# Chebyshev graph convolution, layer norm and a dynamics step over blocked adjacency

A Trainium2 kernel in raw Bass, and a series of changes to it. Each change is traced through the code, then its result is given.

The kernel walks an nb by nb grid of 512 by 512 adjacency blocks in four sweeps, DOWN over the whole grid and UP2, DOWN3 and LAST over triangles of it; every engine but sync follows the generator `rows`. The sync engine streams off-diagonal blocks into the four slots of a_ring; diagonal blocks go to the two places of a_diag. The scalar engine rounds each block, in LAST its first half, to a_high, the vector engine forms a_low, and the scalar and gpsimd engines stage the stationary tiles for the tensor engine, which accumulates in two alternating PSUM banks of acc. Most rows are turned by the tensor engine, and worked on and closed by the vector engine, during the row after, and DOWN3 and LAST end in a mean removal and normalisation. Counting semaphores, with targets held in per-engine registers, order all of this.

## The inputs

The reference program's inputs, by name, type and shape:

~~~text
x: float32 [8192, 64]
adj: float32 [8192, 8192]
L0_gnn_weights: float32 [4, 64, 64]
L0_gnn_bias: float32 [64]
L1_gnn_t: float32 [1]
~~~

## The kernel

This version passes the check below.

~~~python
from contextlib import ExitStack
import concourse.bass as bass
from concourse import mybir
P = 128
ALU = mybir.AluOpType
F32 = mybir.dt.float32
F32R = mybir.dt.float32r
ACT = mybir.ActivationFunctionType
AX_X = mybir.AxisListType.X
SLOTS = 4
CUT = (0, 6, 9, 9)
TURN, STEPS = 2, (1, 0, 3, 3)
SHORT = 4
SPREAD = 3
OWED_STEPS = STEPS[3]
EPS = 1e-5
F_CONST, B_CONST, R_CONST = 1.0, 0.1, 0.01
DOWN, UP2, DOWN3, LAST = range(4)
NOW = (0, 1, 0, 1)
DIAGONAL = (DOWN, DOWN3)
SPLIT_HALVES = (2, 2, 2, 1)
ORDER = ((0, 1, 2, 3),) * 3 + ((2, 3, 0, 1),)
class Row:
    def __init__(self, sweep, r, n, before, store=None):
        self.sweep, self.r, self.n, self.before = sweep, r, n, before
        self.store = store
        self.postpone, self.owed = False, None
        self.diagonal = sweep in DIAGONAL
        latest = n if isinstance(n, int) else CUT[sweep]
        if sweep != LAST:
            latest = max(0, latest - 1)
        steps = STEPS[before[0]] if before else 0
        turn = 1 if sweep != LAST and latest < SHORT else TURN
        self.turn_at = min(turn, latest)
        self.work_at = tuple(min(turn + 1 + k, latest) for k in range(steps))
        self.close_at = min(turn + 1 + steps, latest)
        self.use_at = min(self.close_at + 1, latest) if sweep != LAST else self.close_at
        self.keep_at = self.use_at if before and sweep != LAST and self.close_at != self.use_at else None
        urgent = sweep != LAST and self.close_at == latest and isinstance(n, int) and n > 0
        self.round_first = urgent or (sweep == LAST and isinstance(n, int) and n < CUT[LAST])
        self.diagonal_at = latest if urgent and sweep == DOWN3 else None
        self.split_first = urgent and sweep == UP2
def rows(eng, nb):
    yield Row(DOWN, 0, nb - 1, None)
    with eng.Fori(1, nb) as r:
        yield Row(DOWN, r, nb - 1, (DOWN, r - 1))
    before = (DOWN, nb - 1)
    for n in range(CUT[UP2]):
        yield Row(UP2, nb - 1 - n, n, before)
        before = (UP2, nb - 1 - n)
    with eng.Fori(CUT[UP2], nb) as n:
        yield Row(UP2, (nb - 1) - n, n, (UP2, nb - n))
    before = (UP2, 0)
    for n in range(CUT[DOWN3]):
        yield Row(DOWN3, n, n, before)
        before = (DOWN3, n)
    with eng.Fori(CUT[DOWN3], nb - 1) as n:
        yield Row(DOWN3, n, n, (DOWN3, n - 1))
    yield Row(DOWN3, nb - 1, nb - 1, (DOWN3, nb - 2))
    before, store, owed = (DOWN3, nb - 1), None, None
    for index, r in enumerate(last_head(nb) + [SPREAD]):
        row = Row(LAST, r, (nb - 1) - r, before, store)
        row.owed = owed
        if row.n < SPREAD:
            row.postpone, row.work_at, row.close_at = True, (), None
        owed = (before, store, 3 * nb + index) if row.postpone else None
        yield row
        store = before[1] if before[0] == LAST else None
        before = (LAST, r)
    yield Row(LAST, SPREAD + 1, (nb - 2) - SPREAD, (LAST, SPREAD), store)
    with eng.Fori(SPREAD + 2, nb - CUT[LAST]) as r:
        yield Row(LAST, r, (nb - 1) - r, (LAST, r - 1), r - 2)
    for n in range(CUT[LAST] - 1, SPREAD - 1, -1):
        yield Row(LAST, nb - 1 - n, n, (LAST, nb - 2 - n), nb - 3 - n)
def last_head(nb):
    return [r for k in range(SPREAD) for r in (k, nb - 1 - k)]
def blocks(eng, row):
    first = max(2, row.use_at + 1)
    if isinstance(row.n, int) and row.n <= first:
        yield from range(max(row.n, row.use_at + 1))
        return
    yield from range(first)
    with eng.Fori(first, row.n) as k:
        yield k
def at(k, position):
    return isinstance(k, int) and isinstance(position, int) and k == position
def column(row, k, nb):
    if row.sweep == DOWN:
        return (row.r + 1 + k) % nb
    if row.sweep == UP2:
        return (nb - 1) - k
    if row.sweep == DOWN3:
        return k
    return row.r + 1 + k
class Count:
    def __init__(self, eng, name, top, start=0):
        self.eng, self.top = eng, top
        self.reg = eng.alloc_register(name)
        eng.reg_mov(self.reg, start)
    def value(self):
        return self.eng.snap(self.reg, min_val=0, max_val=self.top)
    def add(self, by=1):
        self.eng.reg_add(self.reg, self.reg, by)
def chebyshev_program(nc: bass.Bass, a_blocks, x_rows, x_cols, weights, bias, out):
    nb, _, _, _, wide = a_blocks.shape
    tiles = wide // P
    half = tiles // 2
    feat = x_cols.shape[0]
    off_diagonal = nb * (nb - 1)
    assert feat == 64 and wide == 512 and (off_diagonal // 2) % SLOTS == 0
    before_last = off_diagonal * 2 + 2 * nb
    many = 4 * nb * nb * tiles
    last_row = nb - 1 - SPREAD
    with ExitStack() as ctx:
        def sb(name, shape, dtype=F32):
            return ctx.enter_context(nc.sbuf_tensor(name, shape, dtype))
        def psum(name, shape):
            return ctx.enter_context(nc.psum_tensor(name, shape, F32))
        def sem(name):
            return ctx.enter_context(nc.semaphore(name))
        a_ring = sb("a_ring", [P, SLOTS, tiles * wide])
        a_diag = sb("a_diag", [P, 2, tiles * wide])
        a_high = sb("a_high", [P, 2, tiles * wide], F32R)
        a_low = sb("a_low", [P, 2, tiles * wide], F32R)
        operand = sb("operand", [P, nb, tiles, 2, 2, feat], F32R)
        staged = sb("staged", [P, tiles, 2, 2 * feat], F32R)
        staged_again = sb("staged_again", [P, tiles, 2, feat])
        staged_last = sb("staged_last", [P, half, 2, feat])
        cols = sb("cols", [P, nb, wide])
        natural = sb("natural", [P, nb, tiles, feat])
        turn_in = sb("turn_in", [P, wide])
        zero = sb("zero", [P, P])
        bias_all = sb("bias_all", [P, feat])
        turn_w = sb("turn_w", [P, 4, P])
        h = sb("h", [P, tiles, feat])
        sq = sb("sq", [P, tiles, feat])
        stat = sb("stat", [P, 2, tiles])
        eps = sb("eps", [P, 1])
        acc = psum("acc", [P, 2, wide])
        turned = psum("turned", [P, tiles, P])
        s_x = [sem(f"s_x{c}") for c in range(4)]
        s_const = sem("s_const")
        s_ident = sem("s_ident")
        s_opinit = sem("s_opinit")
        s_slot = [sem(f"s_slot{i}") for i in range(SLOTS)]
        s_landed = sem("s_landed")
        s_diag = sem("s_diag")
        s_high = sem("s_high")
        s_low = sem("s_low")
        s_high_d = sem("s_high_d")
        s_low_d = sem("s_low_d")
        s_staged_a = sem("s_staged_a")
        s_staged_p = sem("s_staged_p")
        s_tile = sem("s_tile")
        s_again_in = sem("s_again_in")
        s_again = sem("s_again")
        s_zeroed = sem("s_zeroed")
        s_turnin = sem("s_turnin")
        s_turned = sem("s_turned")
        s_result = sem("s_result")
        s_bank = sem("s_bank")
        s_var = sem("s_var")
        s_std = sem("s_std")
        s_out = sem("s_out")
        def staging(sweep, col, t):
            if sweep == LAST:
                return (staged[:, t, 0].rearrange("p (a f) -> p a f", a=2),
                        operand[:, col, t, :, NOW[LAST], :])
            return (staged[:, t].rearrange("p a f -> p (a f)"),
                    operand[:, col, t].rearrange("p a s f -> p (a s f)"))
        block = ctx.enter_context(nc.Block())
        @block.sync
        def _(sp):
            quads = Count(sp, "quads", many)
            former = Count(sp, "former", many)
            former_last = Count(sp, "former_last", many)
            row_at, col_at, edge = (sp.alloc_register(name) for name in ("row_at", "col_at", "edge"))
            sp.reg_mov(row_at, 0)
            sp.reg_mov(col_at, 1)
            def step(sweep):
                if sweep == DOWN:
                    sp.reg_add(col_at, col_at, 1)
                    sp.reg_alu(col_at, col_at, nb, op=ALU.mod)
                    sp.reg_alu(edge, col_at, row_at, op=ALU.is_equal)
                    sp.reg_add(row_at, row_at, edge)
                    sp.reg_add(col_at, col_at, edge)
                    sp.reg_add(col_at, col_at, edge)
                    sp.reg_alu(col_at, col_at, nb, op=ALU.mod)
                elif sweep == UP2:
                    sp.reg_alu(col_at, col_at, 1, op=ALU.subtract)
                    sp.reg_alu(edge, col_at, row_at, op=ALU.is_equal)
                    sp.reg_alu(row_at, row_at, edge, op=ALU.subtract)
                    sp.reg_alu(row_at, row_at, 0, op=ALU.max)
                    sp.reg_alu(edge, edge, nb, op=ALU.mult)
                    sp.reg_alu(col_at, col_at, edge, op=ALU.max)
                    sp.reg_alu(col_at, col_at, nb - 1, op=ALU.min)
                elif sweep == DOWN3:
                    sp.reg_add(col_at, col_at, 1)
                    sp.reg_alu(edge, col_at, row_at, op=ALU.is_equal)
                    sp.reg_add(row_at, row_at, edge)
                    sp.reg_alu(edge, edge, -nb, op=ALU.mult)
                    sp.reg_add(col_at, col_at, edge)
                    sp.reg_alu(col_at, col_at, 0, op=ALU.max)
                else:
                    sp.reg_add(col_at, col_at, 1)
                    sp.reg_alu(edge, col_at, nb, op=ALU.is_equal)
                    sp.reg_add(row_at, row_at, edge)
                    sp.reg_alu(col_at, col_at, nb, op=ALU.mod)
                    sp.reg_alu(edge, edge, row_at, op=ALU.mult)
                    sp.reg_add(col_at, col_at, edge)
                    sp.reg_alu(edge, edge, 1, op=ALU.min)
                    sp.reg_add(col_at, col_at, edge)
            def quad(sweep, first=False, by_tensor=False, places=None):
                q, f = quads.value(), (former_last if by_tensor else former).value()
                for s in range(SLOTS):
                    if not first or s == SLOTS - 1:
                        oldest = (s + 1) % SLOTS
                        sp.wait_ge(s_slot[oldest], 16 * (q if oldest else q + 1))
                        sp.sem_inc(s_landed, 1)
                    if by_tensor:
                        sp.wait_ge(s_tile, f * (SLOTS * tiles) + ((before_last + s) * tiles + half + 1))
                    elif not first:
                        sp.wait_ge(s_low, f * (SLOTS * 2) + (s + 1) * 2)
                    if places:
                        r, c = places[s]
                    else:
                        r = sp.snap(row_at, min_val=0, max_val=nb - 1)
                        c = sp.snap(col_at, min_val=0, max_val=nb - 1)
                    sp.dma_start(a_ring[:, s, :],
                                 a_blocks[r, c].rearrange("p t i -> p (t i)")).then_inc(s_slot[s], 16)
                    if not places:
                        step(sweep)
                quads.add()
                if by_tensor:
                    former_last.add()
                elif not first:
                    former.add()
            quad(DOWN, first=True)
            with sp.Fori(1, off_diagonal // SLOTS) as _q:
                quad(DOWN)
            triangle = off_diagonal // 2 // SLOTS
            for sweep, start in ((UP2, (nb - 2, nb - 1)), (DOWN3, (1, 0))):
                sp.reg_mov(row_at, start[0])
                sp.reg_mov(col_at, start[1])
                with sp.Fori(0, triangle) as _q:
                    quad(sweep)
            places = [(r, c) for r in last_head(nb) for c in range(r + 1, nb)]
            rest = -len(places) % SLOTS
            places += [(SPREAD, SPREAD + 1 + k) for k in range(rest)]
            for q in range(0, len(places), SLOTS):
                quad(LAST, by_tensor=q > 0, places=places[q:q + SLOTS])
            sp.reg_mov(row_at, SPREAD)
            sp.reg_mov(col_at, SPREAD + 1 + rest)
            with sp.Fori(len(places) // SLOTS, triangle) as _q:
                quad(LAST, by_tensor=True)
            for s in range(1, SLOTS):
                sp.wait_ge(s_slot[s], 16 * (off_diagonal // SLOTS + 3 * triangle))
                sp.sem_inc(s_landed, 1)
            sp.wait_ge(s_out, 16 * nb)
        @block.scalar
        def _(act):
            def load_diagonal(r, place):
                act.dma_start(a_diag[:, place, :], a_blocks[r, r].rearrange("p t i -> p (t i)")
                              ).then_inc(s_diag, 16)
            for c in range(4):
                part = slice(c * nb // 4, (c + 1) * nb // 4)
                act.dma_start(natural[:, part], x_rows[:, part]).then_inc(s_x[c], 16)
            act.dma_start(cols[feat:P], x_cols.rearrange("f (b i) -> f b i", i=wide)).then_inc(s_const, 16)
            load_diagonal(0, 0)
            act.dma_start(bias_all[:, :], bias.rearrange("(a f) -> a f", a=1).broadcast_to([P, feat])
                          ).then_inc(s_const, 16)
            act.wait_ge(s_ident, 5)
            act.dma_start(turn_w[0:feat, 0, 0:feat], weights[1]).then_inc(s_const, 16)
            act.dma_start(turn_w[feat:P, 0, 0:feat], weights[0]).then_inc(s_const, 16)
            act.dma_start(turn_w[0:feat, 2, 0:feat], weights[3]).then_inc(s_const, 16)
            act.dma_start(turn_w[feat:P, 2, 0:feat], weights[2]).then_inc(s_const, 16)
            total = Count(act, "total", many)
            ring = Count(act, "ring", many)
            slot_no = Count(act, "slot_no", SLOTS - 1)
            loads = Count(act, "loads", many)
            agains = Count(act, "agains", many)
            closed = Count(act, "closed", many)
            norms = Count(act, "norms", many)
            freed = Count(act, "freed", many)
            tile_freed = Count(act, "tile_freed", many)
            col_at = act.alloc_register("col_at")
            handled = [0]
            owed = []
            def round_block(sweep, source, ready, done):
                high = a_high[:, total.value() % 2, :]
                for g in range(SPLIT_HALVES[sweep]):
                    if handled[0] >= 2:
                        act.wait_ge(s_tile, freed.value() + (ORDER[sweep].index((g + 1) * half - 1) + 1))
                    if g == 0:
                        act.wait_ge(*ready())
                    part = slice(g * half * wide, (g + 1) * half * wide)
                    act.activation(high[:, part], source[:, part], ACT.Copy).then_inc(done, 1)
                if handled[0] >= 2:
                    freed.add(tiles)
            def stage(sweep):
                col = act.snap(col_at, min_val=0, max_val=nb - 1)
                for t in range(half):
                    if handled[0] >= 1:
                        act.wait_ge(s_tile, tile_freed.value() + (ORDER[sweep].index(t) + 1))
                    place, source = staging(sweep, col, t)
                    act.activation(place, source, ACT.Copy).then_inc(s_staged_a, 1)
                if handled[0] >= 1:
                    tile_freed.add(tiles)
                total.add()
                handled[0] += 1
            def deviation():
                norms.add()
                act.wait_ge(s_var, norms.value())
                act.activation(stat[:, 1, :], stat[:, 1, :], ACT.Sqrt, scale=1.0 / feat, bias=eps[:, 0:1]
                               ).then_inc(s_std, 1)
            def store(r, count):
                act.wait_ge(s_result, count)
                act.dma_start(out[r], natural[:, r]).then_inc(s_out, 16)
            def handle_diagonal(row):
                place = loads.value() % 2
                loads.add()
                count = loads.value()
                round_block(row.sweep, a_diag[:, place, :], lambda: (s_diag, count * 16), s_high_d)
                act.reg_mov(col_at, row.r)
                stage(row.sweep)
            def wait_for_result():
                act.wait_ge(s_result, closed.value())
            for row in rows(act, nb):
                for k in blocks(act, row):
                    needs_deviation = at(k, row.close_at) and row.before and row.before[0] in (DOWN3, LAST)
                    if needs_deviation and not (row.round_first and not at(k, row.n)):
                        deviation()
                    if row.owed and at(k, OWED_STEPS):
                        deviation()
                        if row.owed[1] is not None:
                            store(row.owed[1], closed.value())
                        closed.add()
                    use = at(k, row.use_at) and row.before and not row.postpone
                    if use and row.store is not None:
                        store(row.store, closed.value())
                    if use:
                        closed.add()
                    if at(k, row.n):
                        if use and row.before[0] != LAST:
                            wait_for_result()
                        break
                    if at(k, row.diagonal_at):
                        handle_diagonal(row)
                    if handled[0] == 0:
                        act.wait_ge(s_opinit, 1)
                    slot = slot_no.value()
                    round_block(row.sweep, a_ring[:, slot, :], lambda: (s_landed, ring.value() + 1), s_high)
                    if owed:
                        agains.add()
                        act.wait_ge(s_again, agains.value())
                        load_diagonal(owed.pop(), loads.value() % 2)
                    if needs_deviation and row.round_first:
                        deviation()
                    if use and row.before[0] != LAST:
                        wait_for_result()
                    act.reg_mov(col_at, column(row, k, nb))
                    stage(row.sweep)
                    ring.add()
                    slot_no.add()
                    act.reg_alu(slot_no.reg, slot_no.reg, SLOTS, op=ALU.mod)
                if row.diagonal:
                    if row.diagonal_at is None:
                        handle_diagonal(row)
                    if row.diagonal_at is not None:
                        owed[:] = [row.r + 1]
                    elif not (row.sweep == DOWN3 and at(row.r, nb - 1)):
                        act.reg_mov(col_at, (row.r + 1) % nb)
                        if row.before and row.before[0] in DIAGONAL:
                            agains.add()
                            act.wait_ge(s_again, agains.value())
                        elif row.before:
                            agains.add()
                            act.wait_ge(s_again, nb)
                        load_diagonal(act.snap(col_at, min_val=0, max_val=nb - 1), loads.value() % 2)
            deviation()
            store(last_row - 1, 4 * nb - 1)
            store(last_row, 4 * nb)
        @block.gpsimd
        def _(pool):
            nc.gpsimd.memset(zero[:], 0.0)
            nc.gpsimd.memset(eps[:], EPS)
            nc.gpsimd.memset(staged_again[:], 0.0)
            nc.gpsimd.memset(staged_last[:], 0.0)
            nc.gpsimd.memset(turn_w[:], 0.0).then_inc(s_ident, 1)
            pool.wait_ge(s_ident, 1)
            for kind, sides in ((DOWN, (0,)), (UP2, (1,)), (LAST, (0, 1))):
                for side in sides:
                    rows_of_side = slice(side * feat, (side + 1) * feat)
                    nc.gpsimd.affine_select(out=turn_w[rows_of_side, kind, feat:P],
                                            in_=turn_w[rows_of_side, kind, feat:P],
                                            compare_op=ALU.not_equal, fill=1.0, base=0,
                                            pattern=[[-1, feat]], channel_multiplier=1).then_inc(s_ident, 1)
            closed = Count(pool, "closed", many)
            tile_freed = Count(pool, "tile_freed", many)
            col_at = pool.alloc_register("col_at")
            handled = [0]
            pool.wait_ge(s_ident, 5)
            pool.wait_ge(s_opinit, 1)
            def wait_for_result():
                pool.wait_ge(s_result, closed.value())
            def stage(sweep):
                col = pool.snap(col_at, min_val=0, max_val=nb - 1)
                for t in range(half, tiles):
                    if handled[0] >= 1:
                        pool.wait_ge(s_tile, tile_freed.value() + (ORDER[sweep].index(t) + 1))
                    if sweep == LAST:
                        place, source = staged_last[:, t - half, 1, :], natural[:, col, t, :]
                    else:
                        place, source = staging(sweep, col, t)
                    nc.gpsimd.tensor_copy(place, source).then_inc(s_staged_p, 1)
                if handled[0] >= 1:
                    tile_freed.add(tiles)
                handled[0] += 1
            for row in rows(pool, nb):
                for k in blocks(pool, row):
                    if at(k, row.use_at) and row.before:
                        closed.add()
                    if at(k, row.n):
                        break
                    if at(k, row.diagonal_at):
                        pool.reg_mov(col_at, row.r)
                        stage(row.sweep)
                    pool.reg_mov(col_at, column(row, k, nb))
                    if at(k, row.use_at) and row.before and row.before[0] != LAST:
                        wait_for_result()
                    stage(row.sweep)
                if row.diagonal and row.diagonal_at is None:
                    pool.reg_mov(col_at, row.r)
                    if at(row.n, 0) and row.before:
                        wait_for_result()
                    stage(row.sweep)
        @block.tensor
        def _(pe):
            total = Count(pe, "total", many)
            slot_no = Count(pe, "slot_no", SLOTS - 1)
            blocks_landed = Count(pe, "blocks_landed", many, start=off_diagonal * 2)
            ring = Count(pe, "ring", many)
            diag = Count(pe, "diag", many)
            agains = Count(pe, "agains", many)
            row_no = Count(pe, "row_no", many)
            banks = Count(pe, "banks", many, start=1)
            def multiply(sweep, bank, start, on_diagonal=False):
                x = total.value()
                high, low = a_high[:, x % 2, :], a_low[:, x % 2, :]
                count, split = (diag, s_low_d) if on_diagonal else (ring, s_low)
                y = count.value()
                if sweep == LAST:
                    pe.wait_ge(s_landed, blocks_landed.value() + 1)
                    blocks_landed.add()
                for t in ORDER[sweep]:
                    g = t // half
                    if t % half == 0 and g < SPLIT_HALVES[sweep]:
                        pe.wait_ge(split, y + (g + 1))
                    pe.wait_ge(s_staged_a if t < half else s_staged_p, x * half + (t % half + 1))
                    part = slice(t * wide, (t + 1) * wide)
                    if g < SPLIT_HALVES[sweep]:
                        passes = [(staged[:, t, 0, :], high[:, part]), (staged[:, t, 0, :], low[:, part]),
                                  (staged[:, t, 1, :], high[:, part])]
                        if sweep == LAST:
                            passes.pop()
                    else:
                        passes = [(staged_last[:, t - half].rearrange("p s f -> p (s f)"),
                                   a_ring[:, slot_no.value(), part])]
                    for n, (stationary, moving) in enumerate(passes):
                        last = nc.tensor.matmul(acc[:, bank, :], stationary, moving,
                                                start=start and t == ORDER[sweep][0] and n == 0, stop=False,
                                                skip_group_check=True)
                    last.then_inc(s_tile, 1)
                total.add()
                count.add(SPLIT_HALVES[sweep])
                if not on_diagonal:
                    slot_no.add()
                    pe.reg_alu(slot_no.reg, slot_no.reg, SLOTS, op=ALU.mod)
            def multiply_again(bank):
                place = agains.value() % 2
                agains.add()
                pe.wait_ge(s_again_in, agains.value())
                for t in range(tiles):
                    last = nc.tensor.matmul(acc[:, bank, :], staged_again[:, t].rearrange("p s f -> p (s f)"),
                                            a_diag[:, place, t * wide:(t + 1) * wide],
                                            start=False, stop=False, skip_group_check=True)
                last.then_inc(s_again, 1)
            def turn(sweep, number):
                pe.wait_ge(s_turnin, number)
                part = {DOWN: slice(0, P), DOWN3: slice(0, feat)}.get(sweep, slice(feat, P))
                for t in range(tiles):
                    last = nc.tensor.matmul(turned[:, t, part], turn_in[:, t * P:(t + 1) * P],
                                            turn_w[:, sweep, part], start=True, stop=True)
                last.then_inc(s_turned, 1)
            for row in rows(pe, nb):
                number = row_no.value()
                bank, bank_before = number % 2, (number + 1) % 2
                if row.before:
                    if not (row.before[0] == LAST and not at(row.before[1], 0)):
                        pe.wait_ge(s_bank, banks.value())
                    banks.add()
                for k in blocks(pe, row):
                    if at(k, row.turn_at) and row.before:
                        turn(row.before[0], number)
                    if at(k, row.diagonal_at):
                        multiply(row.sweep, bank, at(k, 0), on_diagonal=True)
                    if at(k, row.close_at) and row.before and row.before[0] in DIAGONAL:
                        multiply_again(bank_before)
                    if at(k, row.n):
                        break
                    multiply(row.sweep, bank, at(k, 0) and row.diagonal_at != 0)
                if row.diagonal and row.diagonal_at is None:
                    multiply(row.sweep, bank, at(row.n, 0), on_diagonal=True)
                elif at(row.n, 0):
                    for t in range(tiles):
                        last = nc.tensor.matmul(acc[:, bank, t * P:(t + 1) * P], zero[:], zero[:], start=True,
                                                stop=False, skip_group_check=True)
                    last.then_inc(s_zeroed, 1)
                row_no.add()
            turn(LAST, 4 * nb)
        @block.vector
        def _(dve):
            nc.vector.memset(operand[:, :, :, :, 1, :].bitcast(F32), 0.0)
            for c in range(4):
                part = slice(c * nb // 4, (c + 1) * nb // 4)
                dve.wait_ge(s_x[c], 16)
                nc.vector.tensor_copy(operand[:, part, :, 0, 0, :], natural[:, part])
                dve.drain()
                last = nc.vector.tensor_tensor(operand[:, part, :, 1, 0, :], natural[:, part],
                                               operand[:, part, :, 0, 0, :], ALU.subtract)
            last.then_inc(s_opinit, 1)
            dve.sem_inc(s_bank, 1)
            total = Count(dve, "total", many)
            ring = Count(dve, "ring", many)
            slot_no = Count(dve, "slot_no", SLOTS - 1)
            diag = Count(dve, "diag", many)
            loads = Count(dve, "loads", many)
            agains = Count(dve, "agains", many)
            row_no = Count(dve, "row_no", many)
            norms = Count(dve, "norms", many)
            halves = (slice(0, feat), slice(feat, P))
            def split_block(sweep, source, count, ready, done):
                x, y = total.value(), count.value()
                for g in range(SPLIT_HALVES[sweep]):
                    part = slice(g * half * wide, (g + 1) * half * wide)
                    dve.wait_ge(ready, y + (g + 1))
                    nc.vector.tensor_tensor(a_low[:, x % 2, part], source[:, part],
                                            a_high[:, x % 2, part], ALU.subtract).then_inc(done, 1)
                total.add()
                count.add(SPLIT_HALVES[sweep])
            def take_mean():
                nc.vector.tensor_reduce(out=stat[:, 0, :], in_=h[:], op=ALU.add, axis=AX_X)
                dve.drain()
            def center():
                nc.vector.scalar_tensor_tensor(out=h[:],
                                               in0=stat[:, 0, :].unsqueeze(2).broadcast_to([P, tiles, feat]),
                                               scalar=-1.0 / feat, in1=h[:], op0=ALU.mult, op1=ALU.add)
                dve.drain()
            def square():
                nc.vector.tensor_tensor(sq[:], h[:], h[:], ALU.mult)
                dve.drain()
                nc.vector.tensor_reduce(out=stat[:, 1, :], in_=sq[:], op=ALU.add, axis=AX_X
                                        ).then_inc(s_var, 1)
                norms.add()
            def normalise(r):
                dve.wait_ge(s_std, norms.value())
                nc.vector.reciprocal(stat[:, 0, :], stat[:, 1, :])
                dve.drain()
                return nc.vector.tensor_tensor(natural[:, r], h[:],
                                               stat[:, 0, :].unsqueeze(2).broadcast_to([P, tiles, feat]),
                                               ALU.mult)
            def gather_result(sweep, r, bank, sums, count):
                now = NOW[sweep]
                mine, other = halves[now], halves[1 - now]
                if sweep in DIAGONAL:
                    nc.vector.tensor_copy(turn_in[other], cols[other, r])
                dve.wait_ge(sums, count)
                if sweep == DOWN:
                    nc.vector.tensor_copy(turn_in[mine], acc[mine, bank]).then_inc(s_turnin, 1)
                elif sweep == LAST:
                    nc.vector.tensor_copy(turn_in[other], acc[other, bank])
                    nc.vector.tensor_tensor(turn_in[mine], acc[mine, bank], cols[mine, r], ALU.add
                                            ).then_inc(s_turnin, 1)
                else:
                    nc.vector.scalar_tensor_tensor(out=turn_in[mine], in0=acc[mine, bank], scalar=2.0,
                                                   in1=cols[mine, r], op0=ALU.mult, op1=ALU.add
                                                   ).then_inc(s_turnin, 1)
            def clear_operand(r):
                nc.vector.tensor_copy(operand[:, r, :, :, 1, :],
                                      zero[:, 0:feat].unsqueeze(1).unsqueeze(1).broadcast_to([P, tiles, 2, feat]))
            def store_operand(r, side, value):
                nc.vector.tensor_copy(operand[:, r, :, 0, side, :], value)
                dve.drain()
                return nc.vector.tensor_tensor(operand[:, r, :, 1, side, :], value,
                                               operand[:, r, :, 0, side, :], ALU.subtract)
            def work_on(step, sweep, r, number):
                by_rows, share = turned[:, :, feat:P], turned[:, :, 0:feat]
                if step == 0 and sweep in (DOWN3, LAST):
                    dve.wait_ge(s_turned, number)
                if sweep == DOWN3:
                    if step == 0:
                        nc.vector.tensor_tensor(h[:], natural[:, r], share, ALU.add)
                        dve.drain()
                        take_mean()
                    elif step == 1:
                        center()
                    else:
                        square()
                elif sweep == LAST:
                    outer = stat[:, 0, :]
                    if step == 0:
                        nc.vector.tensor_tensor(sq[:], natural[:, r], by_rows, ALU.mult)
                        nc.vector.tensor_scalar(h[:], natural[:, r], 1.0 - B_CONST, F_CONST, ALU.mult, ALU.add)
                        dve.drain()
                        nc.vector.tensor_reduce(out=outer, in_=sq[:], op=ALU.add, axis=AX_X)
                        dve.drain()
                    elif step == 1:
                        nc.vector.scalar_tensor_tensor(
                            out=h[:], in0=outer.unsqueeze(2).broadcast_to([P, tiles, feat]),
                            scalar=-R_CONST, in1=h[:], op0=ALU.mult, op1=ALU.add)
                        dve.drain()
                    else:
                        take_mean()
                        center()
                        square()
            def store_result(sweep, r, number):
                side = 1 - NOW[sweep]
                by_rows, share = turned[:, :, feat:P], turned[:, :, 0:feat]
                if sweep in (DOWN, UP2):
                    dve.wait_ge(s_turned, number)
                    if sweep == DOWN:
                        nc.vector.tensor_copy(staged_again[:, :, 1, :], by_rows).then_inc(s_again_in, 1)
                    store_operand(r, side, by_rows).then_inc(s_result, 1)
                    if sweep == DOWN:
                        nc.vector.tensor_tensor(natural[:, r], natural[:, r], share, ALU.add)
                elif sweep == DOWN3:
                    normalise(r)
                    dve.drain()
                    nc.vector.tensor_copy(staged_again[:, :, 1, :], natural[:, r]).then_inc(s_again_in, 1)
                    store_operand(r, side, natural[:, r]).then_inc(s_result, 1)
                else:
                    normalise(r).then_inc(s_result, 1)
            def keep_sums(sweep, r, bank):
                now = NOW[sweep]
                mine, other = halves[now], halves[1 - now]
                if sweep in (DOWN, UP2):
                    nc.vector.scalar_tensor_tensor(out=cols[other, r], in0=acc[other, bank], scalar=2.0,
                                                   in1=cols[other, r], op0=ALU.mult, op1=ALU.subtract)
                    nc.vector.tensor_copy(cols[mine, r], turn_in[mine]).then_inc(s_bank, 1)
                elif sweep == DOWN3:
                    nc.vector.tensor_copy(cols[other, r], acc[other, bank]).then_inc(s_bank, 1)
                else:
                    dve.sem_inc(s_bank, 1)
            for row in rows(dve, nb):
                number = row_no.value()
                bank_before = (number + 1) % 2
                blocks_before = total.value()
                def split_ring_block():
                    split_block(row.sweep, a_ring[:, slot_no.value(), :], ring, s_high, s_low)
                    slot_no.add()
                    dve.reg_alu(slot_no.reg, slot_no.reg, SLOTS, op=ALU.mod)
                def keep_row_before():
                    if row.before[0] in DIAGONAL:
                        agains.add()
                        dve.wait_ge(s_again, agains.value())
                    keep_sums(*row.before, bank_before)
                def split_diagonal():
                    split_block(row.sweep, a_diag[:, loads.value() % 2, :], diag, s_high_d, s_low_d)
                    loads.add()
                for k in blocks(dve, row):
                    if at(k, 0) and row.sweep == DOWN3 and not (at(row.r, 0) or at(row.r, nb - 1)):
                        clear_operand(row.r + 1)
                    if not row.before and isinstance(k, int) and 0 < k <= 4:
                        if k == 1:
                            dve.wait_ge(s_const, 6 * 16)
                        part = slice((k - 1) * nb // 4, k * nb // 4)
                        nc.vector.tensor_tensor(
                            natural[:, part], natural[:, part],
                            bias_all[:].unsqueeze(1).unsqueeze(1).broadcast_to([P, nb // 4, tiles, feat]), ALU.add)
                    if at(k, 0) and at(row.diagonal_at, 0):
                        split_diagonal()
                    if at(k, row.turn_at) and row.before:
                        sweep, before = row.before
                        dve.drain()
                        no_block = sweep in (UP2, LAST) and at(before, nb - 1)
                        sums, count = (s_zeroed, 1 if sweep == UP2 else 2) if no_block else (s_tile, blocks_before * tiles)
                        gather_result(sweep, before, bank_before, sums, count)
                        if row.sweep == DOWN3 and at(row.r, 0):
                            clear_operand(0)
                            clear_operand(1)
                        if at(k, row.diagonal_at) and k > 0:
                            split_diagonal()
                    elif at(k, row.diagonal_at):
                        split_diagonal()
                    if at(k, row.close_at) and row.split_first:
                        split_ring_block()
                    if row.owed and isinstance(k, int) and k < OWED_STEPS:
                        work_on(k, *row.owed[0], row.owed[2])
                    if row.owed and at(k, OWED_STEPS):
                        store_result(*row.owed[0], row.owed[2])
                        dve.drain()
                    for step, position in enumerate(row.work_at):
                        if at(k, position):
                            work_on(step, *row.before, number)
                    if at(k, row.close_at) and row.before:
                        store_result(*row.before, number)
                    if at(k, row.n):
                        break
                    if not (at(k, row.close_at) and row.split_first):
                        split_ring_block()
                    if at(k, row.keep_at):
                        keep_row_before()
                if row.diagonal and row.diagonal_at is None:
                    split_diagonal()
                if row.before and row.keep_at is None:
                    keep_row_before()
                row_no.add()
            dve.drain()
            gather_result(LAST, last_row, (4 * nb + 1) % 2, s_tile, total.value() * tiles)
            for step in range(3):
                work_on(step, LAST, last_row, 4 * nb)
            store_result(LAST, last_row, 4 * nb)
def kernel(x, adj, L0_gnn_weights, L0_gnn_bias, L1_gnn_t):
    import numpy as np
    import concourse.bacc as bacc
    from concourse.bass_utils import run_bass_kernel_spmd
    n, feat = x.shape
    wide = 512
    nb, tiles = n // wide, wide // P
    adj, x = np.asarray(adj), np.asarray(x)
    a_blocks = np.ascontiguousarray(
        adj.reshape(nb, wide, nb, tiles, P).transpose(0, 2, 4, 3, 1))
    x_rows = np.ascontiguousarray(x.reshape(nb, tiles, P, feat).transpose(2, 0, 1, 3))
    arrays = {"a_blocks": a_blocks, "x_rows": x_rows, "x_cols": np.ascontiguousarray(x.T),
              "weights": np.ascontiguousarray(L0_gnn_weights), "bias": np.ascontiguousarray(L0_gnn_bias)}
    nc = bacc.Bacc("TRN2", target_bir_lowering=False, num_devices=1)
    args = [nc.dram_tensor(k, v.shape, F32, kind="ExternalInput").ap() for k, v in arrays.items()]
    out = nc.dram_tensor("out", (nb, P, tiles, feat), F32, kind="ExternalOutput").ap()
    chebyshev_program(nc, *args, out)
    result = run_bass_kernel_spmd(nc, [arrays], core_ids=[0])
    got = result.results[0]["out"]
    return np.ascontiguousarray(got.transpose(0, 2, 1, 3).reshape(n, feat))
~~~

## The check

Each version is built for the chip and then run in the instruction-level simulator with its race detector on. The run must end, and the outputs must be finite and agree with the reference within bounds. A version can fail by a data race (a PSUM bank conflict among them), a semaphore race, a deadlock, NaN or inf, wrong values, a read of memory that it has not written, or a refusal by the build. The simulator fills memory that was never written with NaN and refuses most reads of bytes that still belong to an earlier tile.

## Change 1, to the kernel above

~~~diff
--- before.py
+++ after.py
@@ -221,15 +221,11 @@
                         sp.wait_ge(s_tile, f * (SLOTS * tiles) + ((before_last + s) * tiles + half + 1))
                     elif not first:
                         sp.wait_ge(s_low, f * (SLOTS * 2) + (s + 1) * 2)
-                    if places:
-                        r, c = places[s]
-                    else:
-                        r = sp.snap(row_at, min_val=0, max_val=nb - 1)
-                        c = sp.snap(col_at, min_val=0, max_val=nb - 1)
+                    r = sp.snap(row_at, min_val=0, max_val=nb - 1)
+                    c = sp.snap(col_at, min_val=0, max_val=nb - 1)
                     sp.dma_start(a_ring[:, s, :],
                                  a_blocks[r, c].rearrange("p t i -> p (t i)")).then_inc(s_slot[s], 16)
-                    if not places:
-                        step(sweep)
+                    step(sweep)
                 quads.add()
                 if by_tensor:
                     former_last.add()
~~~

The sync engine's quad now always reads its block address from row_at and col_at and always calls step, so the places list passed for the first LAST quads no longer selects blocks. Two things are to be checked: whether row_at and col_at hold the right block when the first LAST quad is issued, and whether a_ring receives LAST blocks in the order rows consumes them.

DOWN3 starts at (1, 0) and loads `triangle * SLOTS`, that is nb(nb - 1)/2, blocks; the last is (nb - 1, nb - 2). `step(DOWN3)` runs after that DMA as well: col_at becomes nb - 1, `edge` is 1, row_at becomes nb, and col_at drops to -1 and is lifted to 0. The next line outside `step` that sets the registers, `sp.reg_mov(row_at, SPREAD)`, stands after the `for q in range(0, len(places), SLOTS)` loop.

Slot 0 of the first LAST quad waits on s_low for DOWN3 splits that do finish, then takes r = nb and c = 0. a_blocks holds nb * nb blocks, numbered 0 to nb * nb - 1, and r * nb + c is nb * nb. `max_val=nb - 1` states a range and leaves the register as it is.

`rows` opens LAST with blocks (0, 1), (0, 2) and so on, while `step(LAST)` from (nb, 0) would give (nb, 1), (nb, 2). That order is wrong too, but the first DMA of the sweep already reads past the end of a_blocks.

Verdict: it reads memory that it has not written, or goes out of bounds.

Result: the version read memory that it had not written, or went out of bounds.

~~~text
OOBError: RegAP byte_offset=268435456 out of bounds for memref a_blocks with byte size max_offset=268435456
~~~

## Change 2, to the kernel above

~~~diff
--- before.py
+++ after.py
@@ -12,7 +12,6 @@
 TURN, STEPS = 2, (1, 0, 3, 3)
 SHORT = 4
 SPREAD = 3
-OWED_STEPS = STEPS[3]
 EPS = 1e-5
 F_CONST, B_CONST, R_CONST = 1.0, 0.1, 0.01
 DOWN, UP2, DOWN3, LAST = range(4)
@@ -24,7 +23,6 @@
     def __init__(self, sweep, r, n, before, store=None):
         self.sweep, self.r, self.n, self.before = sweep, r, n, before
         self.store = store
-        self.postpone, self.owed = False, None
         self.diagonal = sweep in DIAGONAL
         latest = n if isinstance(n, int) else CUT[sweep]
         if sweep != LAST:
@@ -35,7 +33,6 @@
         self.work_at = tuple(min(turn + 1 + k, latest) for k in range(steps))
         self.close_at = min(turn + 1 + steps, latest)
         self.use_at = min(self.close_at + 1, latest) if sweep != LAST else self.close_at
-        self.keep_at = self.use_at if before and sweep != LAST and self.close_at != self.use_at else None
         urgent = sweep != LAST and self.close_at == latest and isinstance(n, int) and n > 0
         self.round_first = urgent or (sweep == LAST and isinstance(n, int) and n < CUT[LAST])
         self.diagonal_at = latest if urgent and sweep == DOWN3 else None
@@ -57,17 +54,13 @@
     with eng.Fori(CUT[DOWN3], nb - 1) as n:
         yield Row(DOWN3, n, n, (DOWN3, n - 1))
     yield Row(DOWN3, nb - 1, nb - 1, (DOWN3, nb - 2))
-    before, store, owed = (DOWN3, nb - 1), None, None
-    for index, r in enumerate(last_head(nb) + [SPREAD]):
-        row = Row(LAST, r, (nb - 1) - r, before, store)
-        row.owed = owed
-        if row.n < SPREAD:
-            row.postpone, row.work_at, row.close_at = True, (), None
-        owed = (before, store, 3 * nb + index) if row.postpone else None
-        yield row
+    before, store = (DOWN3, nb - 1), None
+    for r in last_head(nb):
+        yield Row(LAST, r, (nb - 1) - r, before, store)
         store = before[1] if before[0] == LAST else None
         before = (LAST, r)
-    yield Row(LAST, SPREAD + 1, (nb - 2) - SPREAD, (LAST, SPREAD), store)
+    yield Row(LAST, SPREAD, (nb - 1) - SPREAD, before, store)
+    yield Row(LAST, SPREAD + 1, (nb - 2) - SPREAD, (LAST, SPREAD), before[1])
     with eng.Fori(SPREAD + 2, nb - CUT[LAST]) as r:
         yield Row(LAST, r, (nb - 1) - r, (LAST, r - 1), r - 2)
     for n in range(CUT[LAST] - 1, SPREAD - 1, -1):
@@ -330,12 +323,7 @@
                     needs_deviation = at(k, row.close_at) and row.before and row.before[0] in (DOWN3, LAST)
                     if needs_deviation and not (row.round_first and not at(k, row.n)):
                         deviation()
-                    if row.owed and at(k, OWED_STEPS):
-                        deviation()
-                        if row.owed[1] is not None:
-                            store(row.owed[1], closed.value())
-                        closed.add()
-                    use = at(k, row.use_at) and row.before and not row.postpone
+                    use = at(k, row.use_at) and row.before
                     if use and row.store is not None:
                         store(row.store, closed.value())
                     if use:
@@ -659,11 +647,6 @@
                     split_block(row.sweep, a_ring[:, slot_no.value(), :], ring, s_high, s_low)
                     slot_no.add()
                     dve.reg_alu(slot_no.reg, slot_no.reg, SLOTS, op=ALU.mod)
-                def keep_row_before():
-                    if row.before[0] in DIAGONAL:
-                        agains.add()
-                        dve.wait_ge(s_again, agains.value())
-                    keep_sums(*row.before, bank_before)
                 def split_diagonal():
                     split_block(row.sweep, a_diag[:, loads.value() % 2, :], diag, s_high_d, s_low_d)
                     loads.add()
@@ -694,11 +677,6 @@
                         split_diagonal()
                     if at(k, row.close_at) and row.split_first:
                         split_ring_block()
-                    if row.owed and isinstance(k, int) and k < OWED_STEPS:
-                        work_on(k, *row.owed[0], row.owed[2])
-                    if row.owed and at(k, OWED_STEPS):
-                        store_result(*row.owed[0], row.owed[2])
-                        dve.drain()
                     for step, position in enumerate(row.work_at):
                         if at(k, position):
                             work_on(step, *row.before, number)
@@ -708,12 +686,13 @@
                         break
                     if not (at(k, row.close_at) and row.split_first):
                         split_ring_block()
-                    if at(k, row.keep_at):
-                        keep_row_before()
                 if row.diagonal and row.diagonal_at is None:
                     split_diagonal()
-                if row.before and row.keep_at is None:
-                    keep_row_before()
+                if row.before:
+                    if row.before[0] in DIAGONAL:
+                        agains.add()
+                        dve.wait_ge(s_again, agains.value())
+                    keep_sums(*row.before, bank_before)
                 row_no.add()
             dve.drain()
             gather_result(LAST, last_row, (4 * nb + 1) % 2, s_tile, total.value() * tiles)
~~~

The change removes the postponed closing of rows ahead of the short LAST rows, and moves every keep_sums to the end of its row on the vector engine. Two things are to be checked: whether s_var, s_std and s_result still count the same rows on every engine when short rows close their predecessor, and whether the later s_bank increment still satisfies the tensor engine's row-start wait.

`square` adds 1 to s_var per DOWN3 or LAST row, and `store_result` adds 1 to s_result per row. LAST rows nb - 1, nb - 2 and nb - 3 have n = 0, 1 and 2, so their turn_at, work_at, close_at and use_at all equal n. On the vector engine work and `store_result` stand before `if at(k, row.n): break`; on the scalar engine `deviation()` and `closed.add()` do too. With the tails, s_var and s_std count 2 * nb and s_result reaches 4 * nb, as `store(last_row, 4 * nb)` asks. `before[1]` hands row SPREAD + 1 the store of row nb - 3.

s_bank starts at 1 and each `keep_sums` adds 1, so the end of row i - 1 leaves i. The tensor engine's row i waits for `banks.value()`, also i, before reusing row i - 2's bank. To get there the vector engine needs from the tensor engine only s_tile, s_zeroed, s_turned and s_again of rows up to i - 1, issued before that wait; and what `deviation()` at k = n waits for needs nothing that the scalar engine issues later. Where LAST skips the wait, `keep_sums` reads no PSUM, and `turn` has already waited on s_turnin for that bank's gather.

Verdict: it passes the check.

Result: the version passed the check.

## Change 3, to the kernel above

~~~diff
--- before.py
+++ after.py
@@ -259,14 +259,10 @@
             sp.wait_ge(s_out, 16 * nb)
         @block.scalar
         def _(act):
-            def load_diagonal(r, place):
-                act.dma_start(a_diag[:, place, :], a_blocks[r, r].rearrange("p t i -> p (t i)")
-                              ).then_inc(s_diag, 16)
             for c in range(4):
                 part = slice(c * nb // 4, (c + 1) * nb // 4)
                 act.dma_start(natural[:, part], x_rows[:, part]).then_inc(s_x[c], 16)
             act.dma_start(cols[feat:P], x_cols.rearrange("f (b i) -> f b i", i=wide)).then_inc(s_const, 16)
-            load_diagonal(0, 0)
             act.dma_start(bias_all[:, :], bias.rearrange("(a f) -> a f", a=1).broadcast_to([P, feat])
                           ).then_inc(s_const, 16)
             act.wait_ge(s_ident, 5)
@@ -278,14 +274,12 @@
             ring = Count(act, "ring", many)
             slot_no = Count(act, "slot_no", SLOTS - 1)
             loads = Count(act, "loads", many)
-            agains = Count(act, "agains", many)
             closed = Count(act, "closed", many)
             norms = Count(act, "norms", many)
             freed = Count(act, "freed", many)
             tile_freed = Count(act, "tile_freed", many)
             col_at = act.alloc_register("col_at")
             handled = [0]
-            owed = []
             def round_block(sweep, source, ready, done):
                 high = a_high[:, total.value() % 2, :]
                 for g in range(SPLIT_HALVES[sweep]):
@@ -350,10 +344,6 @@
                         act.wait_ge(s_opinit, 1)
                     slot = slot_no.value()
                     round_block(row.sweep, a_ring[:, slot, :], lambda: (s_landed, ring.value() + 1), s_high)
-                    if owed:
-                        agains.add()
-                        act.wait_ge(s_again, agains.value())
-                        load_diagonal(owed.pop(), loads.value() % 2)
                     if needs_deviation and row.round_first:
                         deviation()
                     if use and row.before[0] != LAST:
@@ -363,25 +353,16 @@
                     ring.add()
                     slot_no.add()
                     act.reg_alu(slot_no.reg, slot_no.reg, SLOTS, op=ALU.mod)
-                if row.diagonal:
-                    if row.diagonal_at is None:
-                        handle_diagonal(row)
-                    if row.diagonal_at is not None:
-                        owed[:] = [row.r + 1]
-                    elif not (row.sweep == DOWN3 and at(row.r, nb - 1)):
-                        act.reg_mov(col_at, (row.r + 1) % nb)
-                        if row.before and row.before[0] in DIAGONAL:
-                            agains.add()
-                            act.wait_ge(s_again, agains.value())
-                        elif row.before:
-                            agains.add()
-                            act.wait_ge(s_again, nb)
-                        load_diagonal(act.snap(col_at, min_val=0, max_val=nb - 1), loads.value() % 2)
+                if row.diagonal and row.diagonal_at is None:
+                    handle_diagonal(row)
             deviation()
             store(last_row - 1, 4 * nb - 1)
             store(last_row, 4 * nb)
         @block.gpsimd
         def _(pool):
+            def load_diagonal(r, place):
+                pool.dma_start(a_diag[:, place, :], a_blocks[r, r].rearrange("p t i -> p (t i)")
+                               ).then_inc(s_diag, 16)
             nc.gpsimd.memset(zero[:], 0.0)
             nc.gpsimd.memset(eps[:], EPS)
             nc.gpsimd.memset(staged_again[:], 0.0)
@@ -397,17 +378,29 @@
                                             pattern=[[-1, feat]], channel_multiplier=1).then_inc(s_ident, 1)
             closed = Count(pool, "closed", many)
             tile_freed = Count(pool, "tile_freed", many)
+            loads = Count(pool, "loads", many)
+            rounded = Count(pool, "rounded", many)
+            agains = Count(pool, "agains", many)
             col_at = pool.alloc_register("col_at")
             handled = [0]
             pool.wait_ge(s_ident, 5)
+            load_diagonal(0, 0)
             pool.wait_ge(s_opinit, 1)
             def wait_for_result():
                 pool.wait_ge(s_result, closed.value())
-            def stage(sweep):
+            def place_free(row):
+                waits = [lambda: (s_high_d, rounded.value() + 2)]
+                if row.before:
+                    waits.append(lambda: (s_again, agains.value() + 1 if row.before[0] in DIAGONAL else nb))
+                return waits
+            def stage(sweep, more=()):
                 col = pool.snap(col_at, min_val=0, max_val=nb - 1)
                 for t in range(half, tiles):
                     if handled[0] >= 1:
                         pool.wait_ge(s_tile, tile_freed.value() + (ORDER[sweep].index(t) + 1))
+                    if t == tiles - 1:
+                        for wait in more:
+                            pool.wait_ge(*wait())
                     if sweep == LAST:
                         place, source = staged_last[:, t - half, 1, :], natural[:, col, t, :]
                     else:
@@ -428,12 +421,20 @@
                     pool.reg_mov(col_at, column(row, k, nb))
                     if at(k, row.use_at) and row.before and row.before[0] != LAST:
                         wait_for_result()
-                    stage(row.sweep)
+                    stage(row.sweep, place_free(row) if at(k, row.diagonal_at) else ())
                 if row.diagonal and row.diagonal_at is None:
                     pool.reg_mov(col_at, row.r)
                     if at(row.n, 0) and row.before:
                         wait_for_result()
-                    stage(row.sweep)
+                    stage(row.sweep, place_free(row))
+                if row.diagonal:
+                    rounded.add(2)
+                    if row.before:
+                        agains.add()
+                    loads.add()
+                    if not (row.sweep == DOWN3 and at(row.r, nb - 1)):
+                        pool.reg_mov(col_at, (row.r + 1) % nb)
+                        load_diagonal(pool.snap(col_at, min_val=0, max_val=nb - 1), loads.value() % 2)
         @block.tensor
         def _(pe):
             total = Count(pe, "total", many)
~~~

The change moves the a_diag loads from the scalar queue to the gpsimd queue, with place_free waits before the last tile of a stage call. Two things are to be checked: whether the s_again and s_high_d waits can be met without the tile that stage still holds back, and whether all reads of an a_diag place have ended before load_diagonal overwrites it.

Where the diagonal ends the row, `stage` holds back its tile t = 3. s_high_d rises in `round_block`, which needs s_diag and s_tile of the block two earlier; s_again rises in `multiply_again`, issued at `close_at`, ahead of the diagonal `multiply`. Where `diagonal_at` is set, the held tile belongs to the ring block: the diagonal was staged without `more`, and the tensor engine issues diagonal `multiply`, `multiply_again`, ring `multiply`. Neither wait needs the held tile.

Row r's load for r + 1 goes to the place of diagonal r - 1, whose readers are the rounding, the vector split and `multiply_again`. The wait for agains + 1 covers the last; the Trainium skill's TensorE page has matmuls complete in program order, so the diagonal `multiply`, which waited on s_low_d and through it on s_high_d, is done too. At DOWN3 row 0 the place held DOWN's last diagonal, and s_again at nb covers that. DOWN row 0 fills an unused place.

s_high_d at rounded + 2 follows the scalar wait on s_diag, so the previous load has landed and only one load counts there at a time.

Verdict: it passes the check.

Result: the version passed the check.

## Change 4, on top of change 3

~~~diff
--- before.py
+++ after.py
@@ -210,7 +210,7 @@
                     sp.reg_add(col_at, col_at, edge)
                     sp.reg_alu(edge, edge, 1, op=ALU.min)
                     sp.reg_add(col_at, col_at, edge)
-            def quad(sweep, first=False, by_tensor=False, places=None):
+            def quad(sweep, first=False, by_tensor=False):
                 q, f = quads.value(), (former_last if by_tensor else former).value()
                 for s in range(SLOTS):
                     if not first or s == SLOTS - 1:
@@ -221,15 +221,11 @@
                         sp.wait_ge(s_tile, f * (SLOTS * tiles) + ((before_last + s) * tiles + half + 1))
                     elif not first:
                         sp.wait_ge(s_low, f * (SLOTS * 2) + (s + 1) * 2)
-                    if places:
-                        r, c = places[s]
-                    else:
-                        r = sp.snap(row_at, min_val=0, max_val=nb - 1)
-                        c = sp.snap(col_at, min_val=0, max_val=nb - 1)
+                    r = sp.snap(row_at, min_val=0, max_val=nb - 1)
+                    c = sp.snap(col_at, min_val=0, max_val=nb - 1)
                     sp.dma_start(a_ring[:, s, :],
                                  a_blocks[r, c].rearrange("p t i -> p (t i)")).then_inc(s_slot[s], 16)
-                    if not places:
-                        step(sweep)
+                    step(sweep)
                 quads.add()
                 if by_tensor:
                     former_last.add()
@@ -239,20 +235,16 @@
             with sp.Fori(1, off_diagonal // SLOTS) as _q:
                 quad(DOWN)
             triangle = off_diagonal // 2 // SLOTS
-            for sweep, start in ((UP2, (nb - 2, nb - 1)), (DOWN3, (1, 0))):
+            for sweep, start in ((UP2, (nb - 2, nb - 1)), (DOWN3, (1, 0)), (LAST, (0, 1))):
                 sp.reg_mov(row_at, start[0])
                 sp.reg_mov(col_at, start[1])
-                with sp.Fori(0, triangle) as _q:
+                if sweep != LAST:
+                    with sp.Fori(0, triangle) as _q:
+                        quad(sweep)
+                else:
                     quad(sweep)
-            places = [(r, c) for r in last_head(nb) for c in range(r + 1, nb)]
-            rest = -len(places) % SLOTS
-            places += [(SPREAD, SPREAD + 1 + k) for k in range(rest)]
-            for q in range(0, len(places), SLOTS):
-                quad(LAST, by_tensor=q > 0, places=places[q:q + SLOTS])
-            sp.reg_mov(row_at, SPREAD)
-            sp.reg_mov(col_at, SPREAD + 1 + rest)
-            with sp.Fori(len(places) // SLOTS, triangle) as _q:
-                quad(LAST, by_tensor=True)
+                    with sp.Fori(1, triangle) as _q:
+                        quad(sweep, by_tensor=True)
             for s in range(1, SLOTS):
                 sp.wait_ge(s_slot[s], 16 * (off_diagonal // SLOTS + 3 * triangle))
                 sp.sem_inc(s_landed, 1)
~~~

The sync engine now loads the LAST blocks with step from (0, 1) instead of through the places list, while rows keeps last_head. Two things are to be checked: whether the block in each a_ring slot is the one whose row and column the other engines process next, and whether the first quad's s_low wait and the later s_tile waits cover the slots' last readers.

`rows` takes LAST in the order 0, nb - 1, 1, nb - 2, 2, while `step(LAST)` from (0, 1) walks rows 0, 1, 2 upward and stays inside the triangle. Row 0 and row 1 match and row nb - 1 takes no block; then row nb - 2 meets (2, 3) in the slot, not (nb - 2, nb - 1). The blocks differ from there. LAST products reach `out` only through `outer`, one number per node, which is broadcast over the features and added to h with `-R_CONST`. `take_mean` and `center` then subtract the feature mean, which removes any such constant, so finite but different products leave `out` in agreement.

The first LAST quad has former equal to the earlier quads less one, so `f * (SLOTS * 2) + (s + 1) * 2` is both split halves of the slot's DOWN3 block; the split is a_ring's last reader there. Later quads wait for three tiles of the block. `ORDER[LAST]` is 2, 3, 0, 1: tiles 2 and 3 read a_ring, and tile 0 waited on s_low, so rounding and split are done.

Verdict: it passes the check.

Result: the version passed the check.

## Change 5, on top of change 2

~~~diff
--- before.py
+++ after.py
@@ -232,20 +232,16 @@
             with sp.Fori(1, off_diagonal // SLOTS) as _q:
                 quad(DOWN)
             triangle = off_diagonal // 2 // SLOTS
-            for sweep, start in ((UP2, (nb - 2, nb - 1)), (DOWN3, (1, 0))):
+            for sweep, start in ((UP2, (nb - 2, nb - 1)), (DOWN3, (1, 0)), (LAST, (0, 1))):
                 sp.reg_mov(row_at, start[0])
                 sp.reg_mov(col_at, start[1])
-                with sp.Fori(0, triangle) as _q:
+                if sweep != LAST:
+                    with sp.Fori(0, triangle) as _q:
+                        quad(sweep)
+                else:
                     quad(sweep)
-            places = [(r, c) for r in last_head(nb) for c in range(r + 1, nb)]
-            rest = -len(places) % SLOTS
-            places += [(SPREAD, SPREAD + 1 + k) for k in range(rest)]
-            for q in range(0, len(places), SLOTS):
-                quad(LAST, by_tensor=q > 0, places=places[q:q + SLOTS])
-            sp.reg_mov(row_at, SPREAD)
-            sp.reg_mov(col_at, SPREAD + 1 + rest)
-            with sp.Fori(len(places) // SLOTS, triangle) as _q:
-                quad(LAST, by_tensor=True)
+                    with sp.Fori(1, triangle) as _q:
+                        quad(sweep, by_tensor=True)
             for s in range(1, SLOTS):
                 sp.wait_ge(s_slot[s], 16 * (off_diagonal // SLOTS + 3 * triangle))
                 sp.sem_inc(s_landed, 1)
~~~

The change drops the places list and has the sync engine walk the whole LAST triangle with step, starting at row 0, column 1. Two things are to be checked: whether former and former_last give s_low and s_tile targets that protect each a_ring slot, and whether the sequence of loaded blocks equals the row order that rows yields through last_head.

Each non-first quad without by_tensor adds 1 to former, so the first LAST quad finds `off_diagonal // SLOTS + 2 * triangle - 1`. Times 8, plus `(s + 1) * 2`, that is the second half split of DOWN3's last block in slot s; the tensor engine reads only a_high and a_low of it. former_last is 0 at the second LAST quad, whose target is `(before_last + s) * tiles + half + 1`: three tiles of LAST block s. Tiles 2 and 3, first in `ORDER[LAST]`, read a_ring, and tile 0 waited on s_low, hence on rounding and split. The `triangle - 1` trips of the loop, of which this quad is the first, move on by 16 tiles each.

places is None in every call, so `step` wraps from (0, nb - 1) to (1, 2) and the last DMA takes (nb - 2, nb - 1). `rows` goes 0, nb - 1, 1, nb - 2, so row nb - 2 is multiplied with block (2, 3), and the sequences part there. The sums feed only `outer`, a single value per node spread across features, and `center` subtracts the feature mean of h. That value cancels, and `out` keeps agreeing.

Verdict: it passes the check.

Result: the version passed the check.

## Change 6, on top of change 3

~~~diff
--- before.py
+++ after.py
@@ -684,7 +684,7 @@
                         sweep, before = row.before
                         dve.drain()
                         no_block = sweep in (UP2, LAST) and at(before, nb - 1)
-                        sums, count = (s_zeroed, 1 if sweep == UP2 else 2) if no_block else (s_tile, blocks_before * tiles)
+                        sums, count = (s_zeroed, 1) if no_block else (s_tile, blocks_before * tiles)
                         gather_result(sweep, before, bank_before, sums, count)
                         if row.sweep == DOWN3 and at(row.r, 0):
                             clear_operand(0)
@@ -695,11 +695,6 @@
                         split_diagonal()
                     if at(k, row.close_at) and row.split_first:
                         split_ring_block()
-                    if row.owed and isinstance(k, int) and k < OWED_STEPS:
-                        work_on(k, *row.owed[0], row.owed[2])
-                    if row.owed and at(k, OWED_STEPS):
-                        store_result(*row.owed[0], row.owed[2])
-                        dve.drain()
                     for step, position in enumerate(row.work_at):
                         if at(k, position):
                             work_on(step, *row.before, number)
@@ -709,18 +704,19 @@
                         break
                     if not (at(k, row.close_at) and row.split_first):
                         split_ring_block()
-                    if at(k, row.keep_at):
-                        keep_row_before()
                 if row.diagonal and row.diagonal_at is None:
                     split_diagonal()
-                if row.before and row.keep_at is None:
-                    keep_row_before()
+                if row.before:
+                    if row.before[0] in DIAGONAL:
+                        agains.add()
+                        dve.wait_ge(s_again, agains.value())
+                    keep_sums(*row.before, bank_before)
                 row_no.add()
             dve.drain()
-            gather_result(LAST, last_row, (4 * nb + 1) % 2, s_tile, total.value() * tiles)
+            gather_result(LAST, nb - 1, (4 * nb + 1) % 2, s_zeroed, 2)
             for step in range(3):
-                work_on(step, LAST, last_row, 4 * nb)
-            store_result(LAST, last_row, 4 * nb)
+                work_on(step, LAST, nb - 1, 4 * nb)
+            store_result(LAST, nb - 1, 4 * nb)
 def kernel(x, adj, L0_gnn_weights, L0_gnn_bias, L1_gnn_t):
     import numpy as np
     import concourse.bacc as bacc
~~~

On the vector engine the change removes the owed-row work, puts keep_sums at row end, alters the s_zeroed counts and makes nb - 1 the final row. Two things are to be checked: whether s_var and s_result receive every increment that deviation and store wait for on the scalar engine, and whether the s_zeroed waits in gather_result guard the acc bank and row being gathered.

`rows` still postpones at LAST row nb - 1, so in row 1 the scalar engine calls `deviation()` for row 0 at k = 3. s_var then holds nb, from the DOWN3 rows, and nb + 1 is awaited. The vector engine's next `square` is at k = 5, behind the split of block 3, which the scalar engine rounds only after that `deviation()`: a circle.

The vector engine gathers row nb - 1 earlier, at k = 2. Its wait is s_zeroed at 1, already given by UP2's first row; the zero matmuls of LAST row nb - 1 raise it to 2. That row has number 3 * nb + 1 and row 1 has 3 * nb + 2, so `bank_before` names the bank just zeroed. The removed `work_on` held the s_turned wait, and the rounding of blocks 0 and 1 waits on s_tile only for row 0's tiles, so the vector engine is ordered after row 0's s_tile and no further.

`nc.vector.tensor_copy(turn_in[other], acc[other, bank])` thus reads a bank whose zero matmuls are unordered with it. The Trainium skill's PSUM page makes this a collision, met before the circle at k = 3.

Verdict: it fails with a data race.

Result: the version failed with a data race.

~~~text
PsumBankConflict: PSUM bank conflict (core 0): DVE READ(acc) and the earlier PE WRITE(acc) both use PSUM bank 1, partitions 0-31, and nothing orders them: the earlier instruction is PE instruction #6566 and engine DVE is only synchronized with PE instructions through #6558. Two engines may not access one 2048-byte PSUM bank within the same 32-partition quadrant at the same time, reads included and whether or not their bytes overlap (here partitions 0-127 on PE and 0-63 on DVE): the bank is one single-ported RAM per partition and the hardware does not arbitrate. On trn2 the NEFF runs to completion and NRT reports TRAINIUM_NC_ERROR_TYPE_PSUM_COLLISION (NRT_EXEC_COMPLETED_WITH_ERR, code 1004), a colliding read can return corrupted data and a colliding Activation or DVE write is mostly dropped; measured for every pairing of a PE write, an Activation read or write and a DVE read or write in one block, clean across quadrants and across banks. Order the two with a semaphore wait, or put them on different banks. (neuron-cc's scheduler fences such pairs, in a pass concourse does not run; Tile serializes the accesses to each PSUM bank.)
[cut]
~~~
